# A change to a kernel

A Trainium2 kernel in raw Bass. Each change is traced through the code before it is run; then its result is given, and at the end why.

## The inputs

From the reference program:

~~~python
kernel_name = 'mk_prb_d2_jaxref_r8_03c680'
~~~

The reference program's inputs, by name, type and shape:

~~~text
L0_attn_x: float32 [8, 512, 128]
L0_attn_w_q: float32 [128, 128]
L0_attn_w_k: float32 [128, 128]
L0_attn_w_v: float32 [128, 128]
L0_attn_g_q: float32 [8]
L0_attn_g_k: float32 [8]
L0_attn_w_o: float32 [128, 128]
L0_attn_b_o: float32 [128]
L0_attn_gamma: float32 [128]
L0_attn_beta: float32 [128]
L0_ffn_Wqkv: float32 [6, 128, 3072]
L0_ffn_q_scale: float32 [6, 64]
L0_ffn_k_scale: float32 [6, 64]
L0_ffn_Wo: float32 [6, 1024, 128]
L0_ffn_ln_g: float32 [6, 128]
L0_ffn_ln_b: float32 [6, 128]
L0_ffn_W1: float32 [6, 128, 682]
L0_ffn_b1: float32 [6, 682]
L0_ffn_W2: float32 [6, 341, 128]
L0_ffn_b2: float32 [6, 128]
L1_attn_w_kv_down: float32 [128, 128]
L1_attn_w_kv_up: float32 [128, 2048]
L1_attn_w_q: float32 [128, 1024]
L1_attn_w_out: float32 [1024, 128]
L1_ffn_r1_w: float32 [64, 134]
L1_ffn_r1_b: float32 [64]
L1_ffn_r2_w: float32 [32, 64]
L1_ffn_w_up: float32 [32, 512, 128]
L1_ffn_w_down: float32 [32, 128, 256]
L1_ffn_a_up: float32 [16, 256, 128]
L1_ffn_a_down: float32 [16, 128, 128]
~~~

## The kernel

This version passes the check below. Parts that the changes do not touch are left out, as marked.

~~~python
from contextlib import ExitStack, contextmanager
import concourse.bass as bass
from concourse import mybir
F32 = mybir.dt.float32
BF16 = mybir.dt.bfloat16
U32 = mybir.dt.uint32
ALU = mybir.AluOpType
ACT = mybir.ActivationFunctionType
AX = mybir.AxisListType
P = 128
D = 128
B, T = 8, 512
N = B * T
NT = N // P
# ... lines 15 to 18 left out
KT = T // P
SHARP, COLLAPSE = 15.0, 0.27
DEPTH, HL, HDL, WIN = 6, 16, 64, 32
INNER = HL * HDL
QK_SCALE = 8.0
DIN = int(D * 4 * 2 / 3)
# ... lines 25 to 31 stand in the diff
GU = 8
CAP = int(1.25 * N / E)
SLOTS = E * CAP
RH = D // 2
NSTAT = 6
# ... lines 37 to 40 left out
def stage(nc, label, *names):
    with ExitStack() as ctx:
        sems = {n: ctx.enter_context(nc.semaphore(f"{label}_{n}")) for n in names}
        with nc.Block() as block:
            yield block, sems
        for s in sems.values():
            nc.gpsimd.sem_clear(s)
        nc.all_engine_barrier()
def load_constants(nc, m, d):
    loads = [
# ... lines 51 to 58 left out
        def _(sp):
            for b in range(B):
                sp.dma_start(m.xrow[:, b * KT:(b + 1) * KT, :], x_v[b]).then_inc(s["x"], 16)
            for dst, src in loads:
                sp.dma_start(dst, src).then_inc(s["loaded"], 16)
            sp.wait_ge(s["x"], 16 * B)
# ... lines 65 to 84 left out
        def _(pe):
            for b in range(B):
                if b >= 4:
                    pe.wait_ge(s["kept"], b - 3)
                for t in range(KT):
                    mm = pe.transpose(m.ps[b % 4][:, t * P:(t + 1) * P], m.xrow[:, b * KT + t, :], m.ident)
                mm.then_inc(s["turned"], 1)
        @block.vector
        def _(dve):
            for b in range(B):
                dve.wait_ge(s["turned"], b + 1)
                dve.tensor_copy(m.xsum[:, b * T:(b + 1) * T], m.ps[b % 4][:, :]).then_inc(s["kept"], 1)
def layer_norm_all(nc, m, src, dst, gamma=None, beta=None, add=None, label="ln"):
    with stage(nc, label, "summed", *NORM_SEMS) as (block, s):
# ... lines 99 to 101 left out
        def _(pe):
# ... lines 103 to 105 left out
            mean, variance, spread = norm_pe(pe, m, s, chunk, ready)
# ... lines 107 to 114 left out
        def _(act):
            square, deviation = norm_act(act, m, s)
            for c in range(B):
                square(c)
                deviation(c)
        @block.vector
        def _(dve):
            if add is not None:
                for c in range(B):
                    here = slice(c * T, (c + 1) * T)
# ... lines 125 to 136 left out
def norm_pe(pe, m, s, src, ready, banks=NORM_BANKS):
# ... lines 138 to 161 left out
def norm_act(act, m, s, banks=NORM_BANKS):
# ... lines 163 to 173 left out
def norm_dve(dve, m, s, src, dst, gamma, beta, banks=NORM_BANKS):
    mean_at, _, spread_at = banks
# ... lines 176 to 210 left out
        prep, acc = m.ps[6], m.ps[7]
        prep_sum = prep[:, 0:1]
        def here(r):
            return slice(r * T, (r + 1) * T)
# ... lines 215 to 450 left out
        last = dve.tensor_scalar(m.rot[:, i, :], m.rot[:, i, :], m.qks[:, i // 2:i // 2 + 1],
                                 QK_SCALE if i < 2 else 1.0, ALU.mult, ALU.mult)
    return last
def local_layer(nc, m, d, layer):
    half = D // 2
    PH, NH, QB = HL // 4, 2 * B, 64
    KB = QB + WIN
    NU = 2 * PH
    NI = NH * KT
    UNITS = ((0, 1, 2), (3, 4, 5), (6, 7), ())
    NK, TAIL = len(FK), B + 2
    FIRST = KT * (NH - 1)
    WO_AT = {2: NH - 2, 5: NH - 1}
    with stage(nc, "loc", "xs", "a", "sq", "t2", "t1", "swap0", "swap1", "swap2", "sum", "ss", "sd", "nt", "rn", "mn",
# ... lines 465 to 470 left out
        scored = s_ps[:, :, 0:PH * KB]
# ... lines 472 to 540 left out
                dve.tensor_scalar(part[0], rk, NORM_MAX, None, ALU.min).then_inc(s["part"], 1)
# ... lines 542 to 545 left out
                dve.tensor_copy(part[1], rk).then_inc(s["part"], 1)
                dve.wait_ge(s["part"], 3 * g + 2)
                dve.tensor_tensor(part[2], rk, part[1], ALU.subtract).then_inc(s["part"], 1)
# ... lines 549 to 578 left out
                dve.tensor_copy(m.pt[0:KB, 0, :], pt_ps[0][0:KB, :]).then_inc(s["ptd"], 1)
# ... lines 580 to 590 left out
                dve.tensor_tensor(m.xc3[:, c % 3, :], fx[c % 2], bank("mean", c), ALU.subtract).then_inc(s["xc"], 1)
# ... lines 592 to 610 left out
            def hidden(c, k):
                u, f = NK * c + k, FK[k]
                dve.wait_ge(s["ge"], u + 1)
                dve.wait_ge(s["arm"], u + 1)
                if u >= 3:
                    dve.wait_ge(s["w2"], u - 2)
                dve.scalar_tensor_tensor(out=m.hid[0:f, u % 3, :], in0=bank("arm", c, k)[0:f, :],
                                         scalar=m.b1[0:f, k:k + 1], in1=m.ge[0:f, u % 2, :],
                                         op0=ALU.add, op1=ALU.mult).then_inc(s["hid"], 1)
# ... lines 620 to 691 left out
                pool.tensor_tensor(out, m.t1[:, u % 4, :], m.t3[:, u % 3, :], ALU.add).then_inc(s["sum"], 1)
# ... lines 693 to 814 left out
            def gelu(c, k):
                u, f = NK * c + k, FK[k]
                act.wait_ge(s["gate"], u + 1)
                if u >= 2:
                    act.wait_ge(s["hid"], u - 1)
                act.activation(m.ge[0:f, u % 2, :], bank("gate", c, k)[0:f, :], ACT.Gelu,
                               bias=m.b1[0:f, NK + k:NK + k + 1]).then_inc(s["ge"], 1)
# ... lines 822 to 846 left out
        def _(pe):
# ... lines 848 to 965 left out
            def mean(c):
# ... lines 967 to 1007 left out
            for i, h, t, g, j in steps():
# ... lines 1009 to 1045 left out
                    for pl in range(PH):
                        spread(g, pl)
                if made:
                    v_proj(g, t)
# ... lines 1050 to 1056 stand in the diff
    NG = NI // 4
    RING, TURN, VAL = 4, 3, 4
# ... lines 1059 to 1077 stand in the diff
                pool.wait_ge(s["ri"], n + 1)
# ... lines 1079 to 1093 stand in the diff
            def stream(r):
                if r:
                    dve.wait_ge(s["q"], NP_ * r)
                dve.tensor_copy(m.xn_b, m.xn[:, here(r)]).then_inc(s["xin"], 1)
# ... lines 1098 to 1100 left out
            def negmax(n):
                dve.wait_ge(s["score"], n + 1)
                if n >= RING:
                    dve.wait_ge(s["exp"], n - RING + 1)
                dve.tensor_reduce(m.nm[:, n % RING, :], s_ps[n % 2][:, :, 0:keys_of(n)], AX.X, ALU.max, negate=True)\
                   .then_inc(s["nm"], 1)
            def row_sums(n):
                dve.wait_ge(s["exp"], n + 1)
                if n >= RING:
                    dve.wait_ge(s["norm"], n - RING + 1)
                dve.reciprocal(m.ri[:, n % RING, :], m.rsum[:, n % RING, :]).then_inc(s["ri"], 1)
            def probs_t(n):
                dve.wait_ge(s["turn"], n + 1)
                if n >= 2:
# ... lines 1115 to 1122 stand in the diff
                if i < NI:
                    negmax(n)
                if 1 <= i < NI + 1:
# ... lines 1126 to 1132 stand in the diff
                    key(NP_ * (r + 1) + 2 * j + 1)
                if i == NI + LAST - 1:
                    dve.wait_ge(s["wo"], r + 1)
                    dve.tensor_tensor(m.xsum[:, here(r)], o_ps, m.xsum[:, here(r)], ALU.add).then_inc(s["out"], 1)
        @block.scalar
        def _(act):
            def latent(r):
                act.wait_ge(s["lat"], r + 1)
                act.activation(m.lat, lat_ps, ACT.Copy).then_inc(s["latc"], 1)
# ... lines 1142 to 1149 left out
            def exps(n):
# ... lines 1151 to 1153 left out
                for a in range(2):
                    last = act.activation(m.pr[:, n % RING, a, 0:keys_of(n)], s_ps[n % 2][:, a, 0:keys_of(n)], ACT.Exp,
                                          bias=m.nm[:, n % RING, a:a + 1], accum_out=m.rsum[:, n % RING, a:a + 1])
# ... lines 1157 to 1186 left out
        def _(pe):
            def latent(r):
# ... lines 1189 to 1233 left out
            def turn(n):
# ... lines 1235 to 1239 left out
                for a in range(2):
                    for kt in range(qt + 1):
                        at = (a * KT + kt) * HP
# ... lines 1243 to 1272 left out
            for r, i, n, j in steps():
# ... lines 1274 to 1279 left out
                if j is not None:
                    if j == 0:
                        latent(r + 1)
                    for u in range(NP_ * (r + 1) + 2 * j, NP_ * (r + 1) + 2 * j + 2):
# ... lines 1284 to 1313 stand in the diff
        def _(pe):
            for c in range(B):
                if c >= 4:
                    pe.wait_ge(s["kept"], c - 3)
                for t in range(KT):
                    mm = pe.transpose(m.ps[c % 4][:, t * P:(t + 1) * P], src[:, c * T + t * P:c * T + (t + 1) * P],
                                      m.ident)
                mm.then_inc(s["turned"], 1)
        @block.vector
        def _(dve):
            for c in range(B):
# ... lines 1325 to 1366 stand in the diff
                sp.dma_start(dst, src).then_inc(s["w"], 16)
# ... lines 1368 to 1419 stand in the diff
            dve.reciprocal(m.red[:, 2, :], m.red[:, 1, :]).then_inc(s["ri"], 1)
# ... lines 1421 to 1448 stand in the diff
            step = [0]
            def then(ins):
                step[0] += 1
                ins.then_inc(s["w"], 1)
                dve.wait_ge(s["w"], step[0])
            for i in range(NT):
                last = dve.max(m.top8[:, i, :], m.probs[:, i, :])
            then(last)
            for i in range(NT):
# ... lines 1458 to 1511 stand in the diff
            for j in range(2):
                then(dve.tensor_tensor(m.wt[:, j, :], m.top8[:, :, j], m.red[:, 1, :], ALU.mult))
            then(dve.tensor_scalar(m.keep, m.slot, 1.0, None, ALU.is_ge))
            then(dve.tensor_tensor(m.wt, m.wt, m.keep, ALU.mult))
# ... lines 1516 to 1518 left out
def experts(nc, m, d, i):
    E2 = E // GRP
    NX = GU * E2
    NP_ = 3
    C2 = CAP - P
    parts = ((0, P), (P, CAP))
    with stage(nc, "moe", *[f"load{n}" for n in range(GU)], "xt", "xtev", "up", "act", "hid", "y", "yev", "out0",
# ... lines 1526 to 1551 left out
        def _(pe):
            def turn(x):
                n, e = divmod(x, E2)
                pe.wait_ge(s[f"load{n}"], 16 * 6)
                if x >= 2:
                    pe.wait_ge(s["xtev"], x - 1)
                pe.transpose(m.ps[x % 2][:, 0:P], m.xe[:, n, 0, e, :], m.ident)
                pe.transpose(m.ps[x % 2][:, P:CAP], m.xe[0:C2, n, 1, e, :], m.ident[0:C2, 0:C2]).then_inc(s["xt"], 1)
# ... lines 1560 to 1591 left out
        def _(act):
            for u in range(NP_ * NX):
                act.wait_ge(s["up"], u + 1)
                if u >= 2:
                    act.wait_ge(s["hid"], u - 1)
                act.activation(m.sg[:, u % 2, :], m.ps[2 + u % 2][:, 0:CAP], ACT.Silu).then_inc(s["act"], 1)
        @block.vector
        def _(dve):
            def turned(x):
# ... lines 1601 to 1605 left out
            for x in range(NX + 1):
                if x + 1 < NX:
                    turned(x + 1)
                for k in range(NP_ if x < NX else 0):
# ... lines 1610 to 1612 left out
                    dve.scalar_tensor_tensor(out=m.hm[:, x % 2, k, :], in0=m.sg[:, (NP_ * x + k) % 2, :],
                                             scalar=ADAPT if k == 2 else 1.0,
                                             in1=m.ps[4 + (NP_ * x + k) % 2][:, 0:CAP], op0=ALU.mult,
                                             op1=ALU.mult).then_inc(s["hid"], 1)
                if x:
                    n, e = divmod(x - 1, E2)
                    if e == 0 and n >= 2:
                        dve.wait_ge(s[f"out{n % 2}"], 16 * 2 * (n // 2))
                    for part, (a, b2) in enumerate(parts):
                        dve.wait_ge(s["y"], 2 * (x - 1) + part + 1)
# ... lines 1623 to 1631 stand in the diff
                if i >= RING:
                    pool.wait_ge(s["acc"], 2 * (i - RING) + 2)
                for j in range(2):
                    pool.indirect_dma_start(m.yt[:, i % RING, j, :], None, d["s_out"],
                                            bass.IndirectOffsetOnAxis(ap=m.slotu[:, j, i:i + 1], axis=0))\
                        .then_inc(got[i % RING], 16)
        @block.vector
        def _(dve):
            for i in range(NT):
                for j in range(2):
                    dve.wait_ge(got[i % RING], 32 * (i // RING + 1))
                    if j:
                        dve.wait_ge(s["acc"], 2 * i + 1)
                    dve.scalar_tensor_tensor(out=m.xo[:, i, :], in0=m.yt[:, i % RING, j, :], scalar=m.wt[:, j, i:i + 1],
                                             in1=m.xo[:, i, :], op0=ALU.mult, op1=ALU.add).then_inc(s["acc"], 1)
        @block.sync
        def _(sp):
            o = d["out"].rearrange("b (t p) d -> b p t d", p=P)
            for b in range(B):
                sp.wait_ge(s["acc"], 2 * KT * (b + 1))
                sp.dma_start(o[b], m.xo[:, b * KT:(b + 1) * KT, :]).then_inc(s["out"], 16)
            sp.wait_ge(s["out"], 16 * B)
def build(nc, d):
    d["s_in"] = nc.dram_tensor("slot_rows", (SLOTS, D), F32, kind="Internal").ap()
    d["s_out"] = nc.dram_tensor("slot_results", (SLOTS + 1, D), F32, kind="Internal").ap()
    with ExitStack() as ctx:
        m = Memory()
        times = {}
        def sb(scope, name, shape, dt=F32):
            times[name] = times.get(name, 0) + 1
            t = scope.enter_context(nc.sbuf_tensor(f"{name}_{times[name]}", shape, dt))
            return t[tuple(slice(None) for _ in shape)]
        psum = ctx.enter_context(nc.psum_tensor("banks", [P, 8, T], F32))
        m.ps = [psum[:, i, :] for i in range(8)]
        m.ps2 = [psum[:, 2 * i:2 * i + 2, :] for i in range(4)]
        m.xsum = sb(ctx, "xsum", [P, N])
        m.xn = sb(ctx, "xn", [P, N])
        m.ident = sb(ctx, "ident", [P, P])
# ... lines 1670 to 1673 left out
        m.zcol = sb(ctx, "zcol", [P, 1])
# ... lines 1675 to 1680 left out
        with ExitStack() as front:
# ... lines 1682 to 1728 left out
                m.wo = sb(scope, "wo", [P, HL // 2, D])
# ... lines 1730 to 1742 left out
                    m.at = sb(inner, "at", [P, 2, HL // 4, T])
                    m.nrm = sb(inner, "nrm", [P, T])
                    m.nm = sb(inner, "nm", [P, 2, HL // 2])
                    m.rsum = sb(inner, "rsum", [P, 2, HL // 2])
                    m.ri = sb(inner, "ri", [P, 2, HL // 2])
# ... lines 1748 to 1758 left out
            layer_norm_all(nc, m, m.xsum, m.xn, add=m.xn, label="ln3")
        m.xr = sb(ctx, "xr", [P, NT, D])
        m.slot = sb(ctx, "slot", [P, 2, NT])
        m.wt = sb(ctx, "wt", [P, 2, NT])
# ... lines 1763 to 1812 stand in the diff
            m.k1 = sb(scope, "k1", [P, H1 // 2, T])
            m.v1 = sb(scope, "v1", [P, KT, HDT])
            m.nm = sb(scope, "nm", [P, 4, 2])
            m.rsum = sb(scope, "rsum", [P, 4, 2])
            m.ri = sb(scope, "ri", [P, 4, 2])
# ... lines 1818 to 1826 stand in the diff
            m.xe = sb(scope, "xe", [P, GU, 2, 2, D])
            m.xeT = sb(scope, "xeT", [P, 2, CAP])
            m.aup = sb(scope, "aup", [P, GU, 2 * AINT])
            m.adn = sb(scope, "adn", [P, GU, D])
            m.wup = sb(scope, "wup", [P, GU, 2, 2 * INTER])
            m.wdn = sb(scope, "wdn", [P, GU, 4, D])
# ... lines 1833 to 1839 stand in the diff
def start_local(nc, m, d):
    with stage(nc, "start", "loaded", "made") as (block, s):
        loads = [(m.rot, d["c_rot"])] + attention_loads(m, d, 0)
        @block.sync
        def _(sp):
            for dst, src in loads:
                sp.dma_start(dst, src).then_inc(s["loaded"], 16)
        @block.vector
        def _(dve):
            dve.memset(m.xs[:, :, 0:1], 0.0)
            dve.memset(m.kz[:, :, 0:WIN], 0.0)
            dve.memset(m.vb[0:WIN, :, 0, :], 0.0)
            dve.wait_ge(s["loaded"], 16 * len(loads))
            rotary_tables(dve, m).then_inc(s["made"], 1)
def constants():
# ... lines 1855 to 1864 left out
    c["c_hmask"] = np.tile(np.kron(np.eye(4, dtype=f), np.ones((HD0, 1), f)), (H0 // 4, 1))
    q, k = np.arange(P)[:, None], np.arange(P)[None, :]
    c["c_causal"] = np.where(k <= q, 0, MASKED).astype(f)
    q, k = np.arange(P)[:, None], np.arange(64 + WIN)[None, :]
# ... lines 1869 to 1874 stand in the diff
            spread[:, pl % 2, pl // 2, h, pl, h, :] = 1
    c["c_spread"] = spread.reshape(3 * HL // 2, HL // 4, P)
    half = np.arange(0, HDL, 2, dtype=f)
    inv_freq = (1.0 / f(10000.0) ** (half / f(HDL))).astype(f)
    t = np.arange(T, dtype=f)
    freqs = t[:, None] * inv_freq[None, :]
    base = ((half + f(0.4 * HDL)) / f(1.4 * HDL)).astype(f)
    power = ((t - T // 2) / f(WIN // 2)).astype(f)
    scale = (base[None, :] ** power[:, None]).astype(f)
# ... lines 1884 to 1889 left out
def laid_out(x):
# ... lines 1891 to 1913 left out
    r1 = a["L1_ffn_r1_w"].T
# ... lines 1915 to 1932 left out
~~~

## The check

Each version is built for the chip and then run in the instruction-level simulator with its race detector on. The run must end, and the outputs must be finite and agree with the reference within bounds. A version can fail by a data race, a semaphore race, a deadlock, NaN or inf, wrong values, a read of memory that it has not written, or a refusal by the build. The simulator fills memory that was never written with NaN and refuses most reads of bytes that still belong to an earlier tile.

## Change 1, to the kernel above

~~~diff
--- before.py
+++ after.py
@@ -25,7 +25,6 @@
 FK = [P, P, DIN - 2 * P]
 H1, HD1 = 16, 64
 R1 = 128
-LR = 4
 HDT = H1 * HD1
 E, INTER, AINT = 32, 256, 128
 GRP = 16
@@ -1050,7 +1049,7 @@
                 if made and t == KT - 1 and g + 1 < NH:
                     proj(g + 1, 0)
                     proj(g + 1, 1)
-def latent_attention(nc, m, d, b):
+def latent_attention(nc, m, d):
     NP_ = H1 // 2
     items = [(qt, p) for qt in range(KT) for p in range(NP_)]
     NI = len(items)
@@ -1059,19 +1058,19 @@
     LAST, HP = VAL + 1, P // 2
     V0 = HDT
     with stage(nc, "lat", "xin", "lat", "latc", "v", "vev", "q", "qev", "k", "kev", "score", "nm", "exp", "ri", "norm",
-               "turn", "pta", "ptd", "pv", "atev", "wo", "out", "ids", "sent") as (block, s):
+               "turn", "pta", "ptd", "pv", "atev", "wo", "out", "sent") as (block, s):
         a_ps, b_ps, v_ps, lat_ps = m.ps[0:2], m.ps[2:4], m.ps[4:6], m.ps[6]
         s_ps, pt_ps, pv_ps, o_ps = m.ps2[0:2], m.ps[4:6], m.ps[6:8], m.ps[7]
         def here(r):
-            return bass.ds((b * LR + r) * T, T)
+            return slice(r * T, (r + 1) * T)
         def keys_of(n):
             return (items[n % NI][0] + 1) * P
         def turned(half, n):
             return half.rearrange("p (a c) -> p a c", a=2)[:, :, 0:keys_of(n) // 2]
         def steps():
-            for r in range(LR):
+            for r in range(B):
                 for i in range(NI + LAST):
-                    yield r, i, r * NI + i, (i - NI if r + 1 < LR and NI <= i < NI + NP_ // 2 else None)
+                    yield r, i, r * NI + i, (i - NI if r + 1 < B and NI <= i < NI + NP_ // 2 else None)
         @block.gpsimd
         def _(pool):
             def normed(n):
@@ -1079,15 +1078,18 @@
                 probs = m.pr[:, n % RING, :, 0:keys_of(n)]
                 pool.tensor_tensor(probs, probs, m.ri[:, n % RING, :].unsqueeze(2).to_broadcast([P, 2, keys_of(n)]),
                                    ALU.mult).then_inc(s["norm"], 1)
-            pool.wait_ge(s["ids"], 1)
-            for t in range(LR * KT):
-                for j in range(2):
-                    pool.indirect_dma_start(d["s_in"], bass.IndirectOffsetOnAxis(ap=m.slotb[:, j, t:t + 1], axis=0),
-                                            m.xrb[:, t, :], None,
-                                            bounds_check=SLOTS - 1, oob_is_err=False).then_inc(s["sent"], 16)
-            for n in range(LR * NI):
+            def send(k):
+                t, j = divmod(k, 2)
+                pool.indirect_dma_start(d["s_in"], bass.IndirectOffsetOnAxis(ap=m.slotu[:, j, t:t + 1], axis=0),
+                                        m.xr[:, t, :], None,
+                                        bounds_check=SLOTS - 1, oob_is_err=False).then_inc(s["sent"], 16)
+            sends = 0
+            for n in range(B * NI):
                 normed(n)
-            pool.wait_ge(s["sent"], 16 * 2 * LR * KT)
+                if n % NI >= NI // 2 and sends < 2 * B * KT:
+                    send(sends)
+                    sends += 1
+            pool.wait_ge(s["sent"], 16 * 2 * B * KT)
             pool.dma_reset()
         @block.vector
         def _(dve):
@@ -1115,8 +1117,6 @@
                     dve.wait_ge(s["pv"], n - 1)
                 dve.tensor_copy(turned(m.pt[:, n % 2, 1, :], n), turned(pt_ps[1], n)).then_inc(s["ptd"], 1)
             stream(0)
-            dve.tensor_copy(m.xrb, m.xr[:, bass.ds(b * LR * KT, LR * KT), :])
-            dve.tensor_copy(m.slotb, m.slotu[:, :, bass.ds(b * LR * KT, LR * KT)]).then_inc(s["ids"], 1)
             for u in range(NP_):
                 key(u)
             for r, i, n, j in steps():
@@ -1126,7 +1126,7 @@
                     row_sums(n - 1)
                 if TURN <= i < NI + TURN:
                     probs_t(n - TURN)
-                if i == NI // 2 and r + 1 < LR:
+                if i == NI // 2 and r + 1 < B:
                     stream(r + 1)
                 if j is not None:
                     key(NP_ * (r + 1) + 2 * j)
@@ -1284,30 +1284,13 @@
                         query(u)
                         key(u)
                 if i == NI + LAST - 1:
-                    if r + 1 < LR:
+                    if r + 1 < B:
                         for u in range(NP_):
                             value(NP_ * (r + 1) + u)
                     pe.wait_ge(s["atev"], NG * (r + 1))
                     for kp in range(NP_):
                         mm = pe.matmul(o_ps, m.w_o1[:, kp, :], m.attnT[:, kp, :], start=(kp == 0), stop=(kp == NP_ - 1))
                     mm.then_inc(s["wo"], 1)
-def load_latent(nc, m, d):
-    loads = [(m.w_kvd, d["L1_attn_w_kv_down"]), (m.w_kvu, d["L1_attn_w_kv_up"]), (m.w_q1, d["L1_attn_w_q"]),
-             (m.w_o1, d["L1_attn_w_out"].rearrange("(k p) d -> p k d", p=P))]
-    with stage(nc, "lload", "loaded", "z", "zeroed") as (block, s):
-        @block.gpsimd
-        def _(pool):
-            pool.memset(m.zrow, 0.0).then_inc(s["z"], 1)
-            pool.wait_ge(s["z"], 1)
-            pool.dma_start(d["s_in"][0:SLOTS, :].rearrange("(p a) d -> p a d", p=P),
-                           m.zrow.unsqueeze(1).to_broadcast([P, SLOTS // P, D])).then_inc(s["zeroed"], 16)
-            pool.dma_start(d["s_out"][SLOTS:SLOTS + 1, :], m.zrow[0:1, :]).then_inc(s["zeroed"], 16)
-            pool.wait_ge(s["zeroed"], 32)
-        @block.sync
-        def _(sp):
-            for dst, src in loads:
-                sp.dma_start(dst, src).then_inc(s["loaded"], 16)
-            sp.wait_ge(s["loaded"], 16 * len(loads))
 def token_rows(nc, m, src, dst, label):
     with stage(nc, label, "turned", "kept") as (block, s):
         @block.tensor
@@ -1325,42 +1308,18 @@
                 dve.wait_ge(s["turned"], c + 1)
                 dve.tensor_copy(dst[:, c * KT:(c + 1) * KT, :].rearrange("p t d -> p (t d)"), m.ps[c % 4])\
                    .then_inc(s["kept"], 1)
-def token_stats(nc, m):
-    with stage(nc, "stats", "dve", "sq", "root") as (block, s):
-        st = lambda i: m.stats[:, :, i]
-        mean_b = m.stats[:, :, 0:1].to_broadcast([P, NT, D])
-        @block.vector
-        def _(dve):
-            dve.tensor_reduce(st(0), m.xr, AX.X, ALU.add).then_inc(s["dve"], 1)
-            dve.tensor_reduce(st(2), m.xr, AX.X, ALU.min).then_inc(s["dve"], 1)
-            dve.tensor_reduce(st(3), m.xr, AX.X, ALU.max).then_inc(s["dve"], 1)
-            dve.wait_ge(s["sq"], 1)
-            dve.tensor_reduce(m.red[:, 0, :], m.sqr, AX.X, ALU.add).then_inc(s["dve"], 1)
-            dve.wait_ge(s["dve"], 4)
-            dve.tensor_scalar(st(0), st(0), 1.0 / D, None, ALU.mult).then_inc(s["dve"], 1)
-            dve.tensor_scalar(m.sqr, m.xr, 1e-6, None, ALU.is_lt).then_inc(s["dve"], 1)
-            dve.wait_ge(s["dve"], 6)
-            dve.scalar_tensor_tensor(out=m.sqr, in0=m.xr, scalar=-1e-6, in1=m.sqr, op0=ALU.is_gt, op1=ALU.mult)\
-               .then_inc(s["dve"], 1)
-            dve.wait_ge(s["dve"], 7)
-            dve.tensor_reduce(st(5), m.sqr, AX.X, ALU.add).then_inc(s["dve"], 1)
-            dve.wait_ge(s["dve"], 8)
-            dve.tensor_scalar(st(5), st(5), 1.0 / D, None, ALU.mult).then_inc(s["dve"], 1)
-            dve.tensor_tensor(m.sqr, m.xr, mean_b, ALU.subtract).then_inc(s["dve"], 1)
-            dve.wait_ge(s["sq"], 2)
-            dve.tensor_reduce(m.red[:, 1, :], m.sqr, AX.X, ALU.add).then_inc(s["dve"], 1)
-        @block.scalar
-        def _(act):
-            act.activation(m.sqr, m.xr, ACT.Square).then_inc(s["sq"], 1)
-            act.wait_ge(s["dve"], 10)
-            act.activation(m.sqr, m.sqr, ACT.Square).then_inc(s["sq"], 1)
-            act.activation(st(4), m.red[:, 0, :], ACT.Sqrt, bias=m.zcol).then_inc(s["root"], 1)
-            act.wait_ge(s["dve"], 11)
-            act.activation(st(1), m.red[:, 1, :], ACT.Sqrt, bias=m.zcol, scale=1.0 / (D - 1)).then_inc(s["root"], 1)
-def router(nc, m, d):
-    with stage(nc, "router", "w", "st", "stev", "h", "hid", "lg", "lgev", "nm", "sub", "exp", "sum", "ri",
+def rows_router(nc, m, d):
+    with stage(nc, "router", "w", "turned", "row", "sq", "under", "small", "mean", "most", "least", "few", "scaled",
+               "msq", "dev", "root", "st", "sta", "std", "h", "hid", "lg", "nm", "sub", "exp", "sum", "ri",
                "probs") as (block, s):
         loads = [(m.r1, d["p_r1"]), (m.r1s, d["p_r1s"]), (m.r1b, d["p_r1b"]), (m.r2, d["p_r2"])]
+        logits = m.ps2[2].rearrange("p a (t e) -> p (a t) e", e=E)
+        def here(c):
+            return slice(c * KT, (c + 1) * KT)
+        def tiles(c):
+            return m.ps[c % 4].rearrange("p (t q) -> p t q", t=KT)
+        def stat(i, c):
+            return m.stats[:, here(c), i]
         @block.sync
         def _(sp):
             for dst, src in loads:
@@ -1368,52 +1327,122 @@
         @block.tensor
         def _(pe):
             for c in range(B):
+                if c >= 4:
+                    pe.wait_ge(s["sq"], c - 3)
+                    pe.wait_ge(s["most"], c - 3)
+                    pe.wait_ge(s["least"], c - 3)
+                    pe.wait_ge(s["mean"], c - 3)
+                for t in range(KT):
+                    mm = pe.transpose(m.ps[c % 4][:, t * P:(t + 1) * P], m.xn[:, c * T + t * P:c * T + (t + 1) * P],
+                                      m.ident)
+                mm.then_inc(s["turned"], 1)
+            pe.wait_ge(s["w"], 16 * len(loads))
+            pe.wait_ge(s["sq"], B)
+            pe.wait_ge(s["most"], B)
+            pe.wait_ge(s["least"], B)
+            pe.wait_ge(s["mean"], B)
+            pe.wait_ge(s["scaled"], 2)
+            pe.wait_ge(s["root"], 2)
+            def turn(c):
                 if c >= 2:
-                    pe.wait_ge(s["stev"], c - 1)
+                    pe.wait_ge(s["sta"], c // 2) if c % 2 == 0 else pe.wait_ge(s["std"], c // 2)
                 for t in range(KT):
                     mm = pe.transpose(m.ps[c % 2][0:NSTAT, t * P:(t + 1) * P], m.stats[:, c * KT + t, :], m.ident)
                 mm.then_inc(s["st"], 1)
-            pe.wait_ge(s["w"], 16 * len(loads))
-            def logits(c):
+            def hidden(c):
+                if c >= 2:
+                    pe.wait_ge(s["hid"], c - 1)
+                pe.matmul(m.ps[2 + c % 2][0:RH, :], m.r1, m.xn[:, c * T:(c + 1) * T], start=True, stop=False)
+                pe.wait_ge(s["std"] if c % 2 else s["sta"], c // 2 + 1)
+                pe.matmul(m.ps[2 + c % 2][0:RH, :], m.r1s, m.statT[:, c * T:(c + 1) * T], start=False, stop=True)\
+                  .then_inc(s["h"], 1)
+            def scored(c):
                 pe.wait_ge(s["hid"], c + 1)
                 for t in range(KT):
-                    i = c * KT + t
-                    mm = pe.matmul(m.ps[4 + i // 16][:, i % 16 * E:(i % 16 + 1) * E], m.rh[:, c % 2, t * P:(t + 1) * P],
-                                   m.r2, start=True, stop=True)
+                    mm = pe.matmul(logits[:, c * KT + t, :], m.rh[:, c % 2, t * P:(t + 1) * P], m.r2, start=True,
+                                   stop=True)
                 mm.then_inc(s["lg"], 1)
+            turn(0)
+            for c in range(B + 1):
+                if c + 1 < B:
+                    turn(c + 1)
+                if c < B:
+                    hidden(c)
+                if c:
+                    scored(c - 1)
+        @block.gpsimd
+        def _(pool):
             for c in range(B):
-                if c >= 2:
-                    pe.wait_ge(s["hid"], c - 1)
-                pe.wait_ge(s["stev"], c + 1)
-                pe.matmul(m.ps[2 + c % 2][0:RH, :], m.r1, m.xn[:, c * T:(c + 1) * T], start=True, stop=False)
-                pe.matmul(m.ps[2 + c % 2][0:RH, :], m.r1s, m.statT[:, c * T:(c + 1) * T], start=False, stop=True)\
-                  .then_inc(s["h"], 1)
-                if c:
-                    logits(c - 1)
-            logits(B - 1)
+                pool.wait_ge(s["row"], c + 1)
+                pool.tensor_scalar(m.sqr[:, here(c), :], m.xr[:, here(c), :], 1e-6, None, ALU.is_lt)\
+                    .then_inc(s["under"], 1)
         @block.scalar
         def _(act):
             for c in range(B):
+                act.wait_ge(s["turned"], c + 1)
+                act.activation(m.xr[:, here(c), :], tiles(c), ACT.Copy).then_inc(s["row"], 1)
+                for t in range(KT):
+                    last = act.activation(m.sq2[:, t, :], tiles(c)[:, t, :], ACT.Square,
+                                          accum_out=m.red[:, 0, c * KT + t:c * KT + t + 1])
+                last.then_inc(s["sq"], 1)
+            act.wait_ge(s["dev"], 1)
+            act.activation(m.stats[:, :, 4], m.red[:, 0, :], ACT.Sqrt, bias=m.zcol).then_inc(s["root"], 1)
+            act.activation(m.stats[:, :, 1], m.red[:, 1, :], ACT.Sqrt, bias=m.zcol).then_inc(s["root"], 1)
+            def gelu(c):
                 act.wait_ge(s["h"], c + 1)
                 if c >= 2:
                     act.wait_ge(s["lg"], c - 1)
                 act.activation(m.rh[:, c % 2, :], m.ps[2 + c % 2][0:RH, :], ACT.Gelu, bias=m.r1b).then_inc(s["hid"], 1)
+            def kept(c):
+                act.wait_ge(s["st"], c + 1)
+                act.activation(m.statT[:, c * T:(c + 1) * T], m.ps[c % 2][0:NSTAT, :], ACT.Copy).then_inc(s["sta"], 1)
+            kept(0)
+            for c in range(B):
+                if c % 2 and c + 1 < B:
+                    kept(c + 1)
+                gelu(c)
             act.wait_ge(s["sub"], 1)
             act.activation(m.probs, m.probs, ACT.Exp).then_inc(s["exp"], 1)
         @block.vector
         def _(dve):
+            def small(c):
+                dve.wait_ge(s["under"], c + 1)
+                dve.scalar_tensor_tensor(out=m.sqr[:, here(c), :], in0=m.xr[:, here(c), :], scalar=-1e-6,
+                                         in1=m.sqr[:, here(c), :], op0=ALU.is_gt, op1=ALU.mult).then_inc(s["small"], 1)
+            def few(c):
+                dve.wait_ge(s["small"], c + 1)
+                dve.tensor_reduce(stat(5, c), m.sqr[:, here(c), :], AX.X, ALU.add).then_inc(s["few"], 1)
             for c in range(B):
+                if c:
+                    small(c - 1)
+                dve.wait_ge(s["turned"], c + 1)
+                dve.tensor_reduce(stat(0, c), tiles(c), AX.X, ALU.add).then_inc(s["mean"], 1)
+                dve.tensor_reduce(stat(2, c), tiles(c), AX.X, ALU.min).then_inc(s["least"], 1)
+                dve.tensor_reduce(stat(3, c), tiles(c), AX.X, ALU.max).then_inc(s["most"], 1)
+                if c:
+                    few(c - 1)
+            small(B - 1)
+            dve.wait_ge(s["mean"], B)
+            dve.tensor_scalar(m.stats[:, :, 0], m.stats[:, :, 0], 1.0 / D, None, ALU.mult).then_inc(s["scaled"], 1)
+            few(B - 1)
+            dve.wait_ge(s["few"], B)
+            dve.tensor_scalar(m.stats[:, :, 5], m.stats[:, :, 5], 1.0 / D, None, ALU.mult).then_inc(s["scaled"], 1)
+            dve.wait_ge(s["scaled"], 1)
+            dve.scalar_tensor_tensor(out=m.red[:, 1, :], in0=m.stats[:, :, 0], scalar=-float(D), in1=m.stats[:, :, 0],
+                                     op0=ALU.mult, op1=ALU.mult).then_inc(s["msq"], 1)
+            dve.wait_ge(s["msq"], 1)
+            dve.wait_ge(s["sq"], B)
+            dve.tensor_tensor(m.red[:, 1, :], m.red[:, 0, :], m.red[:, 1, :], ALU.add).then_inc(s["msq"], 1)
+            dve.wait_ge(s["msq"], 2)
+            dve.tensor_scalar(m.red[:, 1, :], m.red[:, 1, :], 0.0, 1.0 / (D - 1), ALU.max, ALU.mult).then_inc(s["dev"], 1)
+            for c in range(1, B, 2):
                 dve.wait_ge(s["st"], c + 1)
-                dve.tensor_copy(m.statT[:, c * T:(c + 1) * T], m.ps[c % 2][0:NSTAT, :]).then_inc(s["stev"], 1)
+                dve.tensor_copy(m.statT[:, c * T:(c + 1) * T], m.ps[c % 2][0:NSTAT, :]).then_inc(s["std"], 1)
             dve.wait_ge(s["lg"], B)
-            for i in range(2):
-                dve.tensor_copy(m.probs[:, 16 * i:16 * i + 16, :].rearrange("p t e -> p (t e)"), m.ps[4 + i])\
-                   .then_inc(s["lgev"], 1)
-            dve.wait_ge(s["lgev"], 2)
-            dve.tensor_reduce(m.red[:, 0, :], m.probs, AX.X, ALU.max).then_inc(s["nm"], 1)
+            dve.tensor_reduce(m.red[:, 0, :], logits, AX.X, ALU.max).then_inc(s["nm"], 1)
             dve.wait_ge(s["nm"], 1)
             over = lambda a: a.unsqueeze(2).to_broadcast([P, NT, E])
-            dve.tensor_tensor(m.probs, m.probs, over(m.red[:, 0, :]), ALU.subtract).then_inc(s["sub"], 1)
+            dve.tensor_tensor(m.probs, logits, over(m.red[:, 0, :]), ALU.subtract).then_inc(s["sub"], 1)
             dve.wait_ge(s["exp"], 1)
             dve.tensor_reduce(m.red[:, 1, :], m.probs, AX.X, ALU.add).then_inc(s["sum"], 1)
             dve.wait_ge(s["sum"], 1)
@@ -1421,28 +1450,53 @@
             dve.wait_ge(s["ri"], 1)
             dve.tensor_tensor(m.probs, m.probs, over(m.red[:, 2, :]), ALU.mult).then_inc(s["probs"], 1)
 def route(nc, m, d):
-    S4 = N // 4
-    with stage(nc, "route", "io", "msk", "t", "tev", "back", "sl", "w") as (block, s):
+    QT, LIST = NT // 4, 2 * P
+    latent = [(m.w_kvd, d["L1_attn_w_kv_down"]), (m.w_kvu, d["L1_attn_w_kv_up"]), (m.w_q1, d["L1_attn_w_q"]),
+              (m.w_o1, d["L1_attn_w_out"].rearrange("(k p) d -> p k d", p=P))]
+    with stage(nc, "route", "io", "msk", "t", "own", "left", "cnt", "room", "off", "back", "sl", "w", "loaded", "z",
+               "zeroed") as (block, s):
         NTOP = CAP // 8
+        room_ps, off_ps = m.ps[2][:, 0:1], m.ps[3][:, 0:1]
         @block.gpsimd
         def _(pool):
             pool.iota(m.eiota, [[1, E]], base=0, channel_multiplier=0,
                       allow_small_or_imprecise_dtypes=True).then_inc(s["io"], 1)
-            pool.iota(m.ebase, [[0, 1]], base=0, channel_multiplier=CAP,
-                      allow_small_or_imprecise_dtypes=True).then_inc(s["io"], 1)
+            pool.memset(m.zrow, 0.0).then_inc(s["z"], 1)
+            pool.wait_ge(s["z"], 1)
+            pool.dma_start(d["s_in"][0:SLOTS, :].rearrange("(p a) d -> p a d", p=P),
+                           m.zrow.unsqueeze(1).to_broadcast([P, SLOTS // P, D])).then_inc(s["zeroed"], 16)
+            pool.dma_start(d["s_out"][SLOTS:SLOTS + 1, :], m.zrow[0:1, :]).then_inc(s["zeroed"], 16)
+            pool.wait_ge(s["zeroed"], 32)
+        @block.sync
+        def _(sp):
+            sp.dma_start(m.quarters, d["c_quarters"]).then_inc(s["io"], 16)
+            for dst, src in latent:
+                sp.dma_start(dst, src).then_inc(s["loaded"], 16)
+            sp.wait_ge(s["loaded"], 16 * len(latent))
+        @block.scalar
+        def _(act):
+            for i in range(2):
+                act.wait_ge(s["t"], i + 1)
+                act.activation(m.scoreQ[:, i * T:(i + 1) * T], m.ps[i], ACT.Copy).then_inc(s["own"], 1)
         @block.tensor
         def _(pe):
-            pe.wait_ge(s["msk"], 1)
-            for i in range(B):
-                if i >= 4:
-                    pe.wait_ge(s["tev"], i - 3)
-                for t in range(KT):
-                    mm = pe.transpose(m.ps[i % 4][0:E, t * P:(t + 1) * P], m.score[:, i * KT + t, :], m.ident)
-                mm.then_inc(s["t"], 1)
+            pe.wait_ge(s["msk"], 4)
+            for i in range(QT):
+                mm = pe.transpose(m.ps[i // 4][:, i % 4 * P:(i % 4 + 1) * P],
+                                  m.score[:, i, :, :].rearrange("p q e -> p (q e)"), m.ident)
+                if i % 4 == 3:
+                    mm.then_inc(s["t"], 1)
+            pe.wait_ge(s["io"], 17)
+            pe.wait_ge(s["cnt"], 2)
+            pe.matmul(room_ps, m.quarters[:, 0:P], m.cnt[:, 0:1], start=True, stop=False)
+            pe.matmul(room_ps, m.quarters[:, P:2 * P], m.run[:, QT * P - 1:QT * P], start=False, stop=True)\
+              .then_inc(s["room"], 1)
+            pe.wait_ge(s["cnt"], 3)
+            pe.matmul(off_ps, m.quarters[:, P:2 * P], m.run[:, QT * P - 1:QT * P], start=True, stop=True)\
+              .then_inc(s["off"], 1)
             pe.wait_ge(s["sl"], 1)
-            for i in range(NT):
-                mm = pe.transpose(m.ps[4 + i // 16][:, i % 16 * E:(i % 16 + 1) * E], m.slotE[:, i * P:(i + 1) * P],
-                                  m.ident[0:E, 0:E])
+            for i in range(QT):
+                mm = pe.transpose(m.ps[4 + i // 4][:, i % 4 * P:(i % 4 + 1) * P], m.slotQ[:, i * P:(i + 1) * P], m.ident)
             mm.then_inc(s["back"], 1)
         @block.vector
         def _(dve):
@@ -1458,54 +1512,70 @@
                 last = dve.max_index(m.idx8[:, i, :], m.top8[:, i, :], m.probs[:, i, :])
             then(last)
             then(dve.tensor_copy(m.idxf, m.idx8[:, :, 0:2]))
-            dve.wait_ge(s["io"], 2)
+            dve.wait_ge(s["io"], 17)
             es = m.eiota.unsqueeze(1).to_broadcast([P, NT, E])
             for j in range(2):
                 last = dve.tensor_tensor(m.hot[:, j, :, :], es, m.idxf[:, :, j:j + 1].to_broadcast([P, NT, E]),
                                          ALU.is_equal)
             then(last)
-            then(dve.tensor_tensor(m.score, m.hot[:, 0, :, :], m.hot[:, 1, :, :], ALU.add))
-            then(dve.tensor_tensor(m.tmpn, m.probs, m.score, ALU.mult))
-            then(dve.tensor_scalar(m.score, m.score, -1.0, None, ALU.add))
-            dve.tensor_tensor(m.score, m.score, m.tmpn, ALU.add).then_inc(s["msk"], 1)
-            for i in range(B):
+            then(dve.tensor_tensor(m.slotN, m.hot[:, 0, :, :], m.hot[:, 1, :, :], ALU.add))
+            then(dve.tensor_tensor(m.tmpn, m.probs, m.slotN, ALU.mult))
+            for q in range(4):
+                part = slice(q * QT, (q + 1) * QT)
+                dve.scalar_tensor_tensor(out=m.score[:, :, q, :], in0=m.slotN[:, part, :], scalar=-1.0,
+                                         in1=m.tmpn[:, part, :], op0=ALU.add, op1=ALU.add).then_inc(s["msk"], 1)
+            for i in range(2):
                 dve.wait_ge(s["t"], i + 1)
-                dve.tensor_copy(m.scoreE[:, i * T:(i + 1) * T], m.ps[i % 4][0:E, :]).then_inc(s["tev"], 1)
-            dve.wait_ge(s["tev"], B)
-            for q in range(4):
-                last = dve.tensor_copy(m.quart[q * E:(q + 1) * E, :], m.scoreE[:, q * S4:(q + 1) * S4])
+                dve.wait_ge(s["own"], i + 1)
+                last = dve.tensor_copy(m.quart[:, i * T:(i + 1) * T], m.ps[i])
             then(last)
+            dve.memset(m.lists, -2.0)
             for r in range(NTOP):
                 then(dve.max(m.best[:, 8 * r:8 * r + 8], m.quart))
-                then(dve.match_replace(out=m.quart, in_to_replace=m.best[:, 8 * r:8 * r + 8], in_values=m.quart,
-                                       imm_value=-2.0))
+                if r < NTOP - 1:
+                    then(dve.match_replace(out=m.quart, in_to_replace=m.best[:, 8 * r:8 * r + 8], in_values=m.quart,
+                                           imm_value=-2.0))
             for q in range(4):
-                last = dve.tensor_copy(m.cand[:, q * CAP:(q + 1) * CAP], m.best[q * E:(q + 1) * E, :])
+                src = m.best[q * E:(q + 1) * E, :]
+                if q % 2:
+                    last = dve.tensor_copy(m.lists[:, q, LIST - CAP:LIST], src[:, ::-1])
+                else:
+                    last = dve.tensor_copy(m.lists[:, q, 0:CAP], src)
             then(last)
-            for r in range(NTOP):
-                then(dve.max(m.b8, m.cand))
-                if r < NTOP - 1:
-                    then(dve.match_replace(out=m.cand, in_to_replace=m.b8, in_values=m.cand, imm_value=-2.0))
-            thr = m.b8[:, 7:8]
-            then(dve.tensor_scalar(m.gt, m.scoreE, thr, None, ALU.is_gt))
-            dve.tensor_scalar(m.eq, m.scoreE, thr, None, ALU.is_equal)
-            then(dve.tensor_reduce(m.cnt, m.gt, AX.X, ALU.add))
-            then(dve.tensor_scalar(m.room, m.cnt, -1.0, float(CAP), ALU.mult, ALU.add))
-            then(dve.tensor_tensor_scan(m.run, m.eq, m.eq, 0.0, ALU.add, ALU.bypass))
-            then(dve.tensor_scalar(m.run, m.run, m.room, None, ALU.is_le))
-            then(dve.tensor_tensor(m.run, m.run, m.eq, ALU.mult))
-            then(dve.tensor_tensor(m.gt, m.gt, m.run, ALU.add))
-            then(dve.tensor_scalar(m.eq, m.scoreE, 0.0, None, ALU.is_ge))
-            then(dve.tensor_tensor(m.gt, m.gt, m.eq, ALU.mult))
-            then(dve.tensor_tensor_scan(m.run, m.gt, m.gt, 0.0, ALU.add, ALU.bypass))
-            then(dve.tensor_scalar(m.run, m.run, m.ebase, None, ALU.add))
-            dve.tensor_tensor(m.slotE, m.run, m.gt, ALU.mult).then_inc(s["sl"], 1)
+            then(dve.tensor_tensor(m.merged[:, 0], m.lists[:, 0::2, :], m.lists[:, 1::2, :], ALU.max))
+            at, far = 0, LIST // 2
+            while far:
+                pairs = [m.merged[:, z].rearrange("p l (b h x) -> p (l b) h x", h=2, x=far) for z in (at, 1 - at)]
+                dve.tensor_tensor(pairs[1][:, :, 0, :], pairs[0][:, :, 0, :], pairs[0][:, :, 1, :], ALU.max)
+                then(dve.tensor_tensor(pairs[1][:, :, 1, :], pairs[0][:, :, 0, :], pairs[0][:, :, 1, :], ALU.min))
+                at, far = 1 - at, far // 2
+            pair = m.merged[:, at]
+            then(dve.tensor_copy(m.lists[:, 0, 0:CAP], pair[:, 1, CAP - 1::-1]))
+            then(dve.tensor_tensor(m.lists[:, 1, 0:CAP], pair[:, 0, 0:CAP], m.lists[:, 0, 0:CAP], ALU.max))
+            then(dve.tensor_reduce(m.least[:, 0:1], m.lists[:, 1, 0:CAP], AX.X, ALU.min))
+            then(dve.tensor_scalar(m.least[:, 1:2], m.least[:, 0:1], 0.0, -4.0, ALU.is_lt, ALU.mult))
+            then(dve.tensor_tensor(m.least[:, 1:2], m.least[:, 1:2], m.least[:, 0:1], ALU.add))
+            for q in range(4):
+                last = dve.tensor_copy(m.thr[q * E:(q + 1) * E, :], m.least)
+            then(last)
+            then(dve.tensor_scalar(m.gt, m.scoreQ, m.thr[:, 0:1], None, ALU.is_gt))
+            then(dve.tensor_scalar(m.eq, m.scoreQ, m.thr[:, 1:2], None, ALU.is_equal))
+            dve.tensor_reduce(m.cnt, m.gt, AX.X, ALU.add).then_inc(s["cnt"], 1)
+            dve.tensor_tensor_scan(m.run, m.eq, m.eq, 0.0, ALU.add, ALU.bypass).then_inc(s["cnt"], 1)
+            dve.wait_ge(s["room"], 1)
+            then(dve.tensor_scalar(m.room, room_ps, -1.0, float(CAP), ALU.mult, ALU.add))
+            then(dve.scalar_tensor_tensor(out=m.eq, in0=m.run, scalar=m.room, in1=m.eq, op0=ALU.is_le, op1=ALU.mult))
+            then(dve.tensor_tensor(m.gt, m.gt, m.eq, ALU.add))
+            dve.tensor_tensor_scan(m.run, m.gt, m.gt, 0.0, ALU.add, ALU.bypass).then_inc(s["cnt"], 1)
+            dve.wait_ge(s["off"], 1)
+            then(dve.tensor_tensor(m.room, off_ps, m.quarters[:, 2 * P:2 * P + 1], ALU.add))
+            dve.scalar_tensor_tensor(out=m.slotQ, in0=m.run, scalar=m.room, in1=m.gt, op0=ALU.add, op1=ALU.mult)\
+               .then_inc(s["sl"], 1)
             dve.wait_ge(s["back"], 1)
-            for i in range(2):
-                last = dve.tensor_copy(m.slotN[:, 16 * i:16 * i + 16, :].rearrange("p t e -> p (t e)"), m.ps[4 + i])
-            then(last)
+            back = m.ps2[2].rearrange("p a (i q e) -> p q (a i) e", q=4, e=E)
             for j in range(2):
-                then(dve.tensor_tensor(m.tmpn, m.hot[:, j, :, :], m.slotN, ALU.mult))
+                then(dve.tensor_tensor(m.tmpn.rearrange("p (q i) e -> p q i e", q=4),
+                                       m.hot[:, j, :, :].rearrange("p (q i) e -> p q i e", q=4), back, ALU.mult))
                 then(dve.tensor_reduce(m.slot[:, j, :], m.tmpn, AX.X, ALU.add))
             then(dve.tensor_tensor(m.red[:, 0, :], m.top8[:, :, 0], m.top8[:, :, 1], ALU.add))
             then(dve.reciprocal(m.red[:, 1, :], m.red[:, 0, :]))
@@ -1623,9 +1693,9 @@
                         dve.tensor_copy(m.ye[0:b2 - a, n % 2, part, e, :], m.ps[6 + part][0:b2 - a, 0:D])\
                            .then_inc(s["yev"], 1)
 def combine(nc, m, d):
-    with stage(nc, "comb", "got0", "got1", "got2", "got3", "acc", "out") as (block, s):
-        got = [s["got0"], s["got1"], s["got2"], s["got3"]]
-        RING = len(got)
+    RING = 16
+    with stage(nc, "comb", *[f"got{i}" for i in range(RING)], "acc", "out") as (block, s):
+        got = [s[f"got{i}"] for i in range(RING)]
         @block.gpsimd
         def _(pool):
             for i in range(NT):
@@ -1763,50 +1833,47 @@
         m.keep = sb(ctx, "keep", [P, 2, NT])
         m.red = sb(ctx, "red", [P, 3, NT])
         m.slotu = sb(ctx, "slotu", [P, 2, NT], U32)
-        token_rows(nc, m, m.xn, m.xr, "xrows")
         with ExitStack() as scope:
-            m.probs = sb(scope, "probs", [P, NT, E])
+            m.zrow = sb(scope, "zrow", [P, D])
+            m.w_kvd = sb(scope, "w_kvd", [P, R1])
+            m.w_kvu = sb(scope, "w_kvu", [P, 2 * HDT])
+            m.w_q1 = sb(scope, "w_q1", [P, HDT])
+            m.w_o1 = sb(scope, "w_o1", [P, H1 // 2, D])
             with ExitStack() as inner:
+                m.probs = sb(inner, "probs", [P, NT, E])
                 m.stats = sb(inner, "stats", [P, NT, NSTAT])
                 m.sqr = sb(inner, "sqr", [P, NT, D])
+                m.sq2 = sb(inner, "sq2", [P, KT, D])
                 m.statT = sb(inner, "statT", [NSTAT, N])
                 m.r1 = sb(inner, "r1", [P, RH])
                 m.r1s = sb(inner, "r1s", [NSTAT, RH])
                 m.r1b = sb(inner, "r1b", [RH, 1])
                 m.r2 = sb(inner, "r2", [RH, E])
                 m.rh = sb(inner, "rh", [RH, 2, T])
-                token_stats(nc, m)
-                router(nc, m, d)
-            with ExitStack() as inner:
+                rows_router(nc, m, d)
+                m.quarters = sb(inner, "quarters", [P, 2 * P + 1])
                 m.top8 = sb(inner, "top8", [P, NT, 8])
                 m.idxf = sb(inner, "idxf", [P, NT, 2])
                 m.eiota = sb(inner, "eiota", [P, E])
-                m.ebase = sb(inner, "ebase", [E, 1])
                 m.hot = sb(inner, "hot", [P, 2, NT, E])
-                m.score = sb(inner, "score", [P, NT, E])
+                m.score = sb(inner, "score", [P, NT // 4, 4, E])
                 m.tmpn = sb(inner, "tmpn", [P, NT, E])
                 m.slotN = sb(inner, "slotN", [P, NT, E])
-                m.scoreE = sb(inner, "scoreE", [E, N])
+                m.scoreQ = sb(inner, "scoreQ", [P, N // 4])
                 m.quart = sb(inner, "quart", [P, N // 4])
                 m.best = sb(inner, "best", [P, CAP])
-                m.cand = sb(inner, "cand", [E, 4 * CAP])
-                m.b8 = sb(inner, "b8", [E, 8])
-                m.gt = sb(inner, "gt", [E, N])
-                m.eq = sb(inner, "eq", [E, N])
-                m.run = sb(inner, "run", [E, N])
-                m.cnt = sb(inner, "cnt", [E, 1])
-                m.room = sb(inner, "room", [E, 1])
+                m.lists = sb(inner, "lists", [E, 4, 2 * P])
+                m.merged = sb(inner, "merged", [E, 2, 2, 2 * P])
+                m.least = sb(inner, "least", [E, 2])
+                m.thr = sb(inner, "thr", [P, 2])
+                m.gt = sb(inner, "gt", [P, N // 4])
+                m.eq = sb(inner, "eq", [P, N // 4])
+                m.run = sb(inner, "run", [P, N // 4])
+                m.cnt = sb(inner, "cnt", [P, 1])
+                m.room = sb(inner, "room", [P, 1])
                 m.idx8 = sb(inner, "idx8", [P, NT, 8], U32)
-                m.slotE = m.eq
+                m.slotQ = m.quart
                 route(nc, m, d)
-        with ExitStack() as scope:
-            m.zrow = sb(scope, "zrow", [P, D])
-            m.xrb = sb(scope, "xrb", [P, LR * KT, D])
-            m.slotb = sb(scope, "slotb", [P, 2, LR * KT], U32)
-            m.w_kvd = sb(scope, "w_kvd", [P, R1])
-            m.w_kvu = sb(scope, "w_kvu", [P, 2 * HDT])
-            m.w_q1 = sb(scope, "w_q1", [P, HDT])
-            m.w_o1 = sb(scope, "w_o1", [P, H1 // 2, D])
             m.xn_b = sb(scope, "xn_b", [P, T])
             m.lat = sb(scope, "lat", [P, T])
             m.q1 = sb(scope, "q1", [P, H1 // 2, T])
@@ -1818,9 +1885,7 @@
             m.pr = sb(scope, "pr", [P, 4, 2, T])
             m.pt = sb(scope, "pt", [P, 2, 2, T])
             m.attnT = sb(scope, "attnT", [P, H1 // 2, T])
-            load_latent(nc, m, d)
-            with nc.Fori(0, B // LR) as b:
-                latent_attention(nc, m, d, b)
+            latent_attention(nc, m, d)
         m.xo = sb(ctx, "xo", [P, NT, D])
         token_rows(nc, m, m.xsum, m.xo, "orows")
         with ExitStack() as scope:
@@ -1833,7 +1898,7 @@
             m.hm = sb(scope, "hm", [P, 2, 3, CAP])
             m.sg = sb(scope, "sg", [P, 2, CAP])
             m.ye = sb(scope, "ye", [P, 2, 2, 2, D])
-            m.yt = sb(scope, "yt", [P, 4, 2, D])
+            m.yt = sb(scope, "yt", [P, 16, 2, D])
             with nc.Fori(0, GRP // GU) as i:
                 experts(nc, m, d, i)
             combine(nc, m, d)
@@ -1869,6 +1934,9 @@
     band = (k >= q % 64) & (k <= q % 64 + WIN)
     first = band & ((k >= WIN) | (q >= 64))
     c["c_local"] = np.stack([np.tile(np.where(w, 0, MASKED).astype(f), (1, HL // 4)) for w in (first, band)], 1)
+    q, e = np.divmod(np.arange(P), E)
+    same = e[:, None] == e[None, :]
+    c["c_quarters"] = np.concatenate([same, same & (q[:, None] < q[None, :]), (e * CAP)[:, None]], 1).astype(f)
     spread = np.zeros((3, 2, 2, 2, HL // 4, 2, HDL), f)
     for pl in range(HL // 4):
         for h in range(2):
~~~

### Trace

1. Hunks in order.
 - `LR` is dropped. `latent_attention` loses `b`, runs `for r in range(B)` unrolled, loses semaphore "ids", and sends from `m.xr`/`m.slotu` inside the `normed` loop.
 - `load_latent` is removed; its loads and zeroing move into `route`.
 - `token_stats`, `router` and `token_rows(.., "xrows")` become `rows_router`: PSUM banks 0-5, `xr`, `stats`, `sqr`, `sq2`, `red`, `statT`, `probs`.
 - `route` is rewritten over 128 partitions (quarter q, expert e) with a bitonic merge and `c_quarters`.
 - `combine` gets RING 16, and `yt` has 16 slots.
 - `build` moves allocations; `constants` adds `c_quarters`.

2. Row production in `rows_router`. PE for c transposes four tiles into bank c%4. ACT waits `turned` c+1, copies to `xr` and increments `row`; four Squares with `accum_out` follow, and the last increments `sq`. DVE reads the same bank: `tensor_reduce(stat(0, c), tiles(c), ...)`. Are ACT and DVE reading one bank together? Both wait only on `turned >= c+1`. At c=0 ACT's Copy reads bank 0, [128, 512], while DVE's sum reduces bank 0, all quadrants. DVE for c=0 has no `small` first, so both are released by the same increment.

3. Is anything ordering them? ACT's preceding wait is `turned`; DVE's is `turned`. No other semaphore links them: `row`, `sq`, `mean`, `least`, `most` are consumed by Pool, PE, and later DVE code. So nothing orders ACT's read against DVE's read of bank c%4. The Trainium skill's PSUM page states that two engines on one bank and quadrant at once raise `PSUM_COLLISION`, reads against reads included, ScalarE-read with VectorE-read among them. The open point is whether the simulator's race detector counts two reads as a conflict. The check names a data race as accesses nothing orders; ordinary race detection does not flag read against read.

4. Does the passing code hold a comparable pair? In `hidden(c, k)` DVE reads bank("arm") and in `gelu(c, k)` ACT reads bank("gate"), separate names. The new `route` is careful: `act.activation(m.scoreQ[...], m.ps[i], ACT.Copy).then_inc(s["own"], 1)`, and DVE waits `own` i+1 before `tensor_copy(m.quart..., m.ps[i])`. That semaphore exists only to keep ACT and DVE reads of bank i apart, since `quart` needs nothing from `scoreQ`. So the writer of the code treats two reads of a bank as needing order there, and `rows_router` lacks that order.

5. Same-engine pairs in `rows_router`. ACT's Squares overwrite `sq2[:, t]` on each c without a wait; only a write after write on one engine. `few(c-1)` waits `small` c; `small` waits `under` c, which waits `row` c, so `xr` is present. In-place `sqr` by Pool then DVE is ordered. `scaled` 1 waits `mean` B, and `scaled` 2 waits `few` B. `msq` waits `scaled` 1; the second waits `msq` 1 and `sq` B; `dev` follows. Square completion for t=0..2 rides on the last, in order on ACT.

6. Accumulators: does `accum_out` start from zero per instruction? `exps` in the unchanged code uses it with no clearing, and reading `red[:,0]` is otherwise by the wait on `sq`. Variance: sumsq − D·mean², clamped at 0, times 1/(D−1). `scalar=-float(D)` times mean times mean is right. Stat 4 is sqrt of sumsq, as before.

7. Stat transposes. PE waits `sq`, `most`, `least`, `mean` all at B, `scaled` 2, `root` 2. `stat` 2 and 3 are covered by `least` and `most`. Bank c%2: turn(2) waits `sta` 1 (chunk 0 copied by ACT), turn(3) waits `std` 1. Even chunks are evicted by ACT, odd by DVE: kept(0), gelu(0), kept(2), gelu(1), gelu(2), kept(4), gelu(3).
 - PE: turn(0), turn(1), hidden(0), turn(2), hidden(1), scored(0), turn(3), hidden(2). turn(2) needs `sta` 1, done first. hidden(1) needs `std` 1. hidden(2) waits `hid` 1 and `sta` 2; kept(2) comes after gelu(0), and turn(2) is already issued. turn(4) waits `sta` 2. turn(7) waits `std` 3. gelu(2) waits `lg` 1. No cycle.
 - `logits` covers banks 4-5, c*KT+t up to 31, 16 tiles per bank. DVE reads two banks in one operand; it waits `lg` B.

8. Banks 2 and 3 at reuse: hidden(0) writes bank 2 after all row readers, by `sq`, `mean`, `least`, `most` at B. `row` precedes `sq` on ACT. Fine.

9. `route` merge. `NTOP` = 160/8 = 20. `lists` [32, 4, 256] is memset to -2, ordered before the copies by the `then` on DVE's `max`, whose increment follows on the in-order engine. Even q occupies 0:160 descending; odd q is reversed into 96:256. Their maximum is bitonic and holds the top 256. `far` runs 128, 64, ..., 1: eight steps, so `at` ends at 0. `pair[:, 1, CAP-1::-1]` takes list 1's top 160 reversed; the max with list 0 gives the top 160, and its min is the threshold. Without the final replace, `quart` keeps its last values, and nothing reads them; `slotQ` reuses it only after.

10. Threshold below 0: masked scores are -1+... ; `least[1]` becomes thr−4, so `eq` never matches, and `gt` uses thr[0]. With thr = −1, `gt` holds exactly the valid ones above −1; with −2 there are at least CAP entries anyway, as each quarter lists 160 real values. Counts below CAP therefore select scores > −1, all real. Good.

11. Room: `quarters[:, 0:P]` sums counts over quarters per expert; `[:, P:2P]` sums prior quarters' equal counts. room = CAP − both, and run ≤ room. Offset adds earlier quarters plus e·CAP. `cnt` values 2 and 3 are increments by DVE in order. Matmuls write banks 2 and 3, which DVE reads after `room`/`off`; the third matmul goes to bank 3 while DVE reads bank 2. `io` 17 mixes Pool's 1 with the DMA's 16: 17 needs both, since neither alone reaches it.

12. `back` in banks 4-5: free index (a i) q e, token tile q*8+ai, matching `part = slice(q*QT, ...)`. `tmpn` write and `hot` read follow that order.

13. Pool's sends: `n % 32 >= 16` gives 16 per r, 128 over B=8, against 64 sends; all go. The wait is 16*2*32 = 1024. `xr` and `slotu` persist in ctx. Zeroing of `s_in` finishes inside `route` by `zeroed` 32. Latent weights are waited there too. NI = 4*8 = 32 confirmed.

14. Space: `scope` now holds route's inner buffers with the weights. Inner bytes: probs 4096, stats 768, sqr 16384, sq2 2048, statT 16384, rh 4096, hot 8192, score, tmpn and slotN 12288, lists 4096, merged 4096, scoreQ, quart, gt, eq and run 20480; near 95 KiB. Weights: 512+512+8192+4096+4096. With xsum, xn and xr at 48 KiB the sum is about 160 KiB, under the limit. `yt` grows 12 KiB in the expert scope, whose total involves omitted lines.

15. `combine`: 16 `got` semaphores, each slot used twice, the reuse waiting `acc` 2(i−16)+2. Correct.

16. Weighing. The scatter from `xr` inside the `normed` loop closes by `pool.wait_ge(s["sent"], ...)`. Everything traced closes except step 3: ACT's Copy and DVE's reduce on bank c%4, released by one increment, with no order either way. The class list counts a PSUM bank conflict as a data race, and `own` in `route` orders just such a pair. Against that, both are reads, and the simulator may tolerate reads together. `rows_router` is built around shared reading, with four separate semaphores releasing the bank, and read pairs do not change bytes. Whether the race detector counts them is not shown by any printed line; the forecast leans slightly to the pass, with the bank conflict the chief risk.

Verdict before the run: it passes the check (chance of passing: 60 in 100).

### Result

The version failed with a data race.

~~~text
PsumBankConflict: PSUM bank conflict (core 0): Activation READ(banks) and the earlier DVE READ(banks) both use PSUM bank 0, partitions 0-31, and nothing orders them: the earlier instruction is DVE instruction #4944 and engine Activation is only synchronized with DVE instructions through #4941.
Prior Instruction I-14529 : DVE TensorReduce out=[dt.float32@stats_1_set+3:[[192, 128], [6, 4]]] in=[dt.float32@banks_set:[[4096, 128], [128, 4], [1, 128]]] op=AluOpType.max axis=AxisListType.X  update:S[router_most]++1
Current Instruction I-14442 : ACT Activation wait:S[router_turned]>=1 out=[dt.float32@xr_1_set:[[4096, 128], [1, 512]]] in=[dt.float32@banks_set:[[4096, 128], [1, 512]], 0, 1, 0] func=ActivationFunctionType.Copy  update:S[router_row]++1
~~~

## Trying a fix

Step 3 found this. The message's ACT Copy and DVE max reduce read bank 0 together; ACT, released by `router_turned` 1, knows DVE only through #4941, and the reduce is #4944. Waiting on `sq` before the three reduces orders every chunk; `route` already has `own`.

~~~diff
--- before.py
+++ after.py
@@ -1417,4 +1417,5 @@
                     small(c - 1)
                 dve.wait_ge(s["turned"], c + 1)
+                dve.wait_ge(s["sq"], c + 1)
                 dve.tensor_reduce(stat(0, c), tiles(c), AX.X, ALU.add).then_inc(s["mean"], 1)
                 dve.tensor_reduce(stat(2, c), tiles(c), AX.X, ALU.min).then_inc(s["least"], 1)
~~~

The last Square of chunk c raises `sq` after the Copy and earlier Squares, so DVE reads bank c % 4 only after ACT. PE waits for the reduces before refilling the bank, so ACT's next read follows them. ACT's row loop waits only on `turned`, so no cycle appears. The remaining risk is a hidden second fault: the repeated `sq2` writes, 64 scatters before `pool.dma_reset()`, or the new merge in `route`. Chance of passing: 80 in 100.

The patched version failed with a data race.

~~~text
RaceCondition: Single-core race (core 0)
WRITE(sq2_1) without proper synchronization with prior op WRITE(sq2_1) which is Activation instruction #5674, but this WRITE is only synchronized with Activation instructions through #5672.
Prior Instruction I-14443 : ACT Activation out=[dt.float32@sq2_1_set:[[512, 128], [1, 128]], dt.float32@red_1_set:[[96, 128], [1, 1]]] in=[dt.float32@banks_set:[[4096, 128], [1, 128]], 0, 1, 0] func=ActivationFunctionType.Square 
Current Instruction I-14449 : ACT Activation out=[dt.float32@sq2_1_set:[[512, 128], [1, 128]], dt.float32@red_1_set+4:[[96, 128], [1, 1]]] in=[dt.float32@banks_set+512:[[4096, 128], [1, 128]], 0, 1, 0] func=ActivationFunctionType.Square 
~~~

### A second try, on top of the first

The first fault is gone: no bank conflict is reported, and a race it hid now shows. Both instructions are ACT Squares. The prior one, #5674, reads bank 0 at offset 0 and accumulates into `red` at 0: c = 0, t = 0. The current one reads offset 512, bank 1, and accumulates at 4 = `c * KT + t`: c = 1, t = 0. Both write `m.sq2[:, 0, :]`, since `sq2` has only KT slots and every chunk reuses them. Chunk 1 waits for `turned` 2 alone, which for c < 4 rests on no Square, so ACT is synchronized through #5672 only. The change brought in `sq2` without that wait, and step 5 passed over it. A repair must make chunk c's Squares wait for chunk c - 1's; `sq` already counts them, and a wait costs no space, unlike a larger `sq2`.

~~~diff
--- before.py
+++ after.py
@@ -1382,4 +1382,6 @@
                 act.wait_ge(s["turned"], c + 1)
                 act.activation(m.xr[:, here(c), :], tiles(c), ACT.Copy).then_inc(s["row"], 1)
+                if c:
+                    act.wait_ge(s["sq"], c)
                 for t in range(KT):
                     last = act.activation(m.sq2[:, t, :], tiles(c)[:, t, :], ACT.Square,
~~~

Before chunk c's Squares ACT waits for `sq` c, raised by the last Square of chunk c - 1, so each slot's earlier write is complete. That increment comes from an instruction already issued on ACT, so no deadlock arises. The other same-engine rewrites in `rows_router` and `route`, such as `red`, `run`, `merged` and `tmpn`, each have a wait. Numerical agreement of the merge and the later scatters are the chief risk. Chance of passing: 83 in 100.

The patched version passed the check.

The first run shows the bank conflict gone; the second run passes with both waits, and the patched version was not run on a chip. The patch cures both faults. It gives up the overlap of DVE's three reductions with ACT's Copy and Squares on the same chunk, while different chunks may still overlap. The `sq2` wait was not tested without the first. DVE's older wait on `turned` is now implied by `sq` and could go.

## Why change 1 failed

The deciding rule for the first fault is in the Trainium skill's PSUM page, and the message applies it: two engines on one bank and quadrant collide, reads against reads included. Before the change, `token_rows` let DVE alone read the bank, and `token_stats` worked on `m.xr` in SBUF.

The rule for the second fault is that, in this check, issue order on ScalarE does not order two writes of the same SBUF bytes: the later one needs a wait that covers the earlier one, or an explicit drain between them. The old `token_stats` wrote `m.sqr` for all tiles with one Square, and its second Square followed a wait on `dve`.

A chip would be exposed too to the first fault: the page measured `PSUM_COLLISION`, status 1004 and mostly wrong data for overlapping ScalarE and VectorE reads. This kernel on a chip is not run. For the second fault, no line reads `sq2`, so the order of its writes cannot change an output; the second wait satisfies the check and does not repair a wrong value.

The trace in hindsight. Steps 2 and 3 found the first conflict and cited the rule (step 2 names the sum, the message the max), and step 4 noticed that `own` in `route` orders two such reads. Step 3 then set "ordinary race detection does not flag read against read" against this, with nothing to support it. Step 16 added that "read pairs do not change bytes", which the cited page contradicts: colliding readers mostly get wrong data. The page's rule and the single shared `turned` wait should have settled the verdict as a failure.

Step 5 saw that the Squares overwrite `sq2[:, t]` on each c without a wait, and dismissed it as "only a write after write on one engine". The second run failed on exactly that pair, so step 16's "Everything traced closes except step 3" was false as well.

Step 4 was wrong that `own` "exists only to keep ACT and DVE reads of bank i apart": DVE later reads `m.scoreQ` in `dve.tensor_scalar(m.gt, m.scoreQ, m.thr[:, 0:1], None, ALU.is_gt)`, and `own` is the only wait that orders this after ACT's write. Step 3's definition of a data race and step 16's "class list" are not in the printed check, which says only that a version fails by a data race. Step 16 also let four semaphores that release the bank to PE count as design evidence, though none of them orders ACT's reads against DVE's reads of the same chunk.

Step 6 closed the accumulator's start value only by an unchanged use, which is weak; neither failure turns on it, and the patched version's outputs agree with the reference. Step 11 has the matmul into bank 3 run while DVE reads bank 2, but that matmul waits for `cnt` 3, which DVE raises only after its read of `room_ps`; neither failure turns on this.

To carry over. When a fusion makes ScalarE and VectorE both read a PSUM bank after one producer's increment, look for a wait between the two readers. Reads of one bank and quadrant by two engines collide, so a shared start signal is not enough. When a loop reuses a scratch tile, look also for a wait between its successive writes, even where one engine makes them all and nothing reads the tile.
